# A change to a kernel

A Trainium2 kernel in raw Bass. Each change is traced through the code before it is run; then its result is given, and at the end why.

## The inputs

From the reference program:

~~~python
kernel_name = 'mk_seq_postln_d1_jaxref_r8_615207'
_drawn_inputs = setup_inputs
def setup_inputs(seed: int=0):
    np.random.seed(seed)
    _w = jnp.asarray
    def _L0_attn_setup():
        import jax, jax.numpy as jnp
        import numpy as np
        from jax import lax
        D_MODEL = 128
        N_HEADS = 8
        D_HEAD = 64
        D_INNER = N_HEADS * D_HEAD
        B, T = (4, 512)
        LN_EPS = 1e-05
        NORM_EPS = 1e-12
        key = jax.random.key(seed)
        ks = jax.random.split(key, 6)
        s_proj = (2.0 / (D_MODEL + D_INNER)) ** 0.5
        x = jax.random.normal(ks[0], (B, T, D_MODEL), jnp.float32)
        Wq = jax.random.normal(ks[1], (D_MODEL, D_INNER), jnp.float32) * s_proj
        Wk = jax.random.normal(ks[2], (D_MODEL, D_INNER), jnp.float32) * s_proj
        Wv = jax.random.normal(ks[3], (D_MODEL, D_INNER), jnp.float32) * s_proj
        Wa = jax.random.normal(ks[4], (D_MODEL, D_INNER), jnp.float32) * s_proj
        ba = jnp.full((D_INNER,), 3.0, jnp.float32)
        Wo = jax.random.normal(ks[5], (D_INNER, D_MODEL), jnp.float32) * s_proj
        gamma = jnp.ones((D_MODEL,), jnp.float32)
        beta = jnp.zeros((D_MODEL,), jnp.float32)
        return {'x': x, 'Wq': Wq, 'Wk': Wk, 'Wv': Wv, 'Wa': Wa, 'ba': ba, 'Wo': Wo, 'gamma': gamma, 'beta': beta}
    _L0_attn_in = _L0_attn_setup()
    def _L0_ffn_setup():
        import jax, jax.numpy as jnp
        import numpy as np
        H = 128
        F = 512
        E = 8
        K = 2
        B, S = (2, 128)
        key = jax.random.key(seed)
        k0, k1, k2, k3, k4 = jax.random.split(key, 5)
        s = 0.02
        x = jax.random.normal(k0, (B, S, H), dtype=jnp.float32)
        Wr = jax.random.normal(k1, (E, H), dtype=jnp.float32) * s
        W1 = jax.random.normal(k2, (E, H, F), dtype=jnp.float32) * s
        W3 = jax.random.normal(k3, (E, H, F), dtype=jnp.float32) * s
        W2 = jax.random.normal(k4, (E, F, H), dtype=jnp.float32) * s
        return {'x': x, 'Wr': Wr, 'W1': W1, 'W2': W2, 'W3': W3}
    _L0_ffn_in = _L0_ffn_setup()
    _d = {'L0_attn_x': _L0_attn_in['x'], 'L0_attn_Wq': _L0_attn_in['Wq'], 'L0_attn_Wk': _L0_attn_in['Wk'], 'L0_attn_Wv': _L0_attn_in['Wv'], 'L0_attn_Wa': _L0_attn_in['Wa'], 'L0_attn_ba': _L0_attn_in['ba'], 'L0_attn_Wo': _L0_attn_in['Wo'], 'L0_attn_gamma': _L0_attn_in['gamma'], 'L0_attn_beta': _L0_attn_in['beta'], 'L0_ffn_Wr': _L0_ffn_in['Wr'], 'L0_ffn_W1': _L0_ffn_in['W1'], 'L0_ffn_W2': _L0_ffn_in['W2'], 'L0_ffn_W3': _L0_ffn_in['W3']}
    _x0 = _d['L0_attn_x']
    _d['L0_attn_x'] = jax.random.normal(jax.random.fold_in(jax.random.key(seed), 1), (16, 256, 128), dtype=_x0.dtype)
    del _x0
    return _d
def setup_inputs(seed=0):
    import zlib
    import numpy as np
    out = dict(_drawn_inputs(seed))
    spreads = {'L0_attn_ba': (3.0, 0.2), 'L0_attn_gamma': (1.0, 0.2), 'L0_attn_beta': (0.0, 0.1)}
    factors = {'L0_ffn_Wr': 7.781, 'L0_ffn_W1': 6.858, 'L0_ffn_W2': 6.834, 'L0_ffn_W3': 6.823}
    for name, (base, spread) in spreads.items():
        noise = np.random.default_rng([zlib.crc32(name.encode()), seed]).standard_normal(out[name].shape)
        drawn = base * np.exp(spread * noise) if base else spread * noise
        out[name] = jnp.asarray(drawn.astype(out[name].dtype))
    for name, factor in factors.items():
        out[name] = (out[name] * factor).astype(out[name].dtype)
    return out
~~~

## The kernel

This version passes the check below. Parts that the changes do not touch are left out, as marked.

~~~python
import math
from contextlib import ExitStack
import concourse.bass as bass
import concourse.mybir as mybir
P = 128
F32 = mybir.dt.float32
I32 = mybir.dt.int32
U32 = mybir.dt.uint32
ALU = mybir.AluOpType
ACT = mybir.ActivationFunctionType
AXIS = mybir.AxisListType
LN_EPS = 1e-5
# ... lines 13 to 17 left out
def at_least(eng, sem, count):
    if isinstance(count, int) and count <= 0:
        return
    eng.wait_ge(sem, count)
def build(nc, x, wq, wk, wv, wa, ba_t, wo, gamma, beta, wr_t, w1, w2, w3, out):
    B, T, D = x.shape
    DI = wq.shape[1]
    G = DI // P
    HG = 2
    H = G * HG
    DH = DI // H
    E, _, F = w1.shape
    FC = F // P
    NT = B * T
    TPB = T // P
    NTILES = NT // P
    BLK = 512
# ... lines 35 to 40 stand in the diff
        def sb(name, shape, dt=F32):
            return ctx.enter_context(nc.sbuf_tensor(name, shape, dt))
        def sem(name):
            return ctx.enter_context(nc.semaphore(name))
        x_sb = sb("x_sb", [P, NTILES, D])
        y_sb = sb("y_sb", [P, NTILES, D])
# ... lines 47 to 52 left out
        w1_sb = sb("w1_sb", [P, E, F])
        w3_sb = sb("w3_sb", [P, E, F])
        w2_sb = sb("w2_sb", [P, E, FC, D])
# ... lines 56 to 59 left out
        ident = sb("ident", [P, P])
        causal = sb("causal", [P, 3 * P])
        head_sel = sb("head_sel", [P, G, H])
        keep = sb("keep", [P, G, T])
        eps_sb = sb("eps_sb", [P, 1])
        log_scale = sb("log_scale", [P, 1])
# ... lines 66 to 71 stand in the diff
        s_x = sem("x_loaded")
        s_w = sem("attention_weights_loaded")
        s_wm = sem("expert_weights_loaded")
        s_id0 = sem("ident_zeroed")
        s_id = sem("ident_ready")
# ... lines 77 to 82 stand in the diff
        s_xh = sem("ln0_normalised")
        s_xt = sem("ln0_transposed")
# ... lines 85 to 94 left out
        y_done, rng_done = sem("y_done"), sem("rng_done")
        xs_done, lc_raw, lc_done = sem("xs_done"), sem("lc_raw"), sem("lc_done")
# ... lines 97 to 102 stand in the diff
            nc.vector.tensor_tensor(var[:], st[:, :, 2], st[:, :, 5], ALU.add).then_inc(done, 1)
            dve.wait_ge(done, base + 3)
            nc.vector.tensor_scalar(mean[:], mean[:], 0.5, None, ALU.mult).then_inc(done, 1)
            nc.vector.scalar_tensor_tensor(tmp[:], tmp[:], 0.25, tmp[:], ALU.mult, ALU.mult).then_inc(done, 1)
            dve.wait_ge(done, base + 5)
            nc.vector.scalar_tensor_tensor(var[:], var[:], 1.0 / D, tmp[:], ALU.mult, ALU.add).then_inc(done, 1)
        with nc.Block() as block, ExitStack() as c0:
            xh = c0.enter_context(nc.sbuf_tensor("xh", [P, 2, TB, D], F32))
# ... lines 111 to 113 left out
            pT = [c0.enter_context(nc.psum_tensor(f"pT{i}", [P, BLK], F32)) for i in range(2)]
            @block.sync
            def _(sp):
                for n in range(4):
                    k = NTILES // 4
                    sp.dma_start(x_sb[:, n * k:(n + 1) * k, :], x_d[:, n * k:(n + 1) * k, :]).then_inc(s_x, 16)
                sp.dma_start(w1_sb[:], w1.rearrange("e h f -> h e f")).then_inc(s_wm, 16)
                sp.dma_start(w2_sb[:], w2.rearrange("e (c p) h -> p e c h", p=P)).then_inc(s_wm, 16)
            @block.scalar
            def _(act):
# ... lines 124 to 137 left out
                def write_xn(n, p):
                    act.wait_ge(s_xt, n + 1)
                    nc.scalar.activation(xnT[:, bass.ds(n * BLK, BLK)], pT[p][:], ACT.Identity,
                                         scale=gamma_sb[:, 0:1], bias=beta_sb[:, 0:1]).then_inc(s_xn, 1)
# ... lines 142 to 145 left out
            def _(pool):
                nc.gpsimd.memset(ident[:], 0.0).then_inc(s_id0, 1)
                nc.gpsimd.memset(causal[:], 1.0).then_inc(s_const0, 1)
                nc.gpsimd.memset(head_sel[:], 1.0).then_inc(s_const0, 1)
                nc.gpsimd.memset(ones_col[:], 1.0).then_inc(s_const0, 1)
                nc.gpsimd.memset(keep[:], 1.0).then_inc(s_const0, 1)
# ... lines 152 to 161 stand in the diff
                                            base=0, pattern=[[1, P]], channel_multiplier=-1).then_inc(s_const, 1)
                nc.gpsimd.affine_select(out=head_sel[:], in_=head_sel[:], compare_op=ALU.is_ge, fill=0.0,
                                        base=0, pattern=[[P, G], [-DH, H]],
                                        channel_multiplier=1).then_inc(s_const, 1)
                pool.wait_ge(s_const, 3)
                nc.gpsimd.affine_select(out=head_sel[:], in_=head_sel[:], compare_op=ALU.is_ge, fill=0.0,
# ... lines 168 to 175 stand in the diff
                with dve.Fori(0, NTILES // TB) as j:
                    for t in range(TB):
                        nc.vector.bn_stats(st0[:, bass.ds(j * TB + t, 1), :].rearrange("p a s -> p (a s)"),
                                           x_sb[:, bass.ds(j * TB + t, 1), :].rearrange("p a d -> p (a d)")
# ... lines 180 to 198 left out
                def transpose(n, p):
                    at_least(pe, s_xn, n - 1)
                    pe.wait_ge(s_xh, TB * (n + 1))
                    for t in range(TB):
                        mm = nc.tensor.transpose(pT[p][:, t * P:(t + 1) * P], xh[:, p, t, :], ident[:])
                    mm.then_inc(s_xt, 1)
# ... lines 205 to 209 left out
        with nc.Block() as block, ExitStack() as c1:
            def sb1(name, shape):
                return c1.enter_context(nc.sbuf_tensor(name, shape, F32))
            def ps1(name, shape):
                return c1.enter_context(nc.psum_tensor(name, shape, F32))
# ... lines 215 to 236 left out
            def rows(loop_engine, step):
# ... lines 238 to 243 left out
                step(B - 1, 1)
            def is_last(i):
                return isinstance(i, int) and i == B - 1
            @block.tensor
# ... lines 248 to 254 stand in the diff
                                              start=True, stop=True)
                    return mm
                def gates_q_k(b):
                    at_least(pe, kd_done, b)
# ... lines 259 to 263 left out
                def v_norms(b, p):
                    pe.wait_ge(qd_done, b + 1)
                    pe.wait_ge(xs_done, b + 1)
                    for n in range(TPB):
                        mm = nc.tensor.matmul(pV[:, n, :], xs[:, p, n * P:(n + 1) * P], wv_sb[:],
# ... lines 269 to 305 left out
                def project_out(b):
                    pe.wait_ge(o_copied, 2 * b + 2)
                    pe.wait_ge(masked, H * b + H - 1)
                    for n in range(TPB):
                        for g in range(G):
                            mm = nc.tensor.matmul(pY[:, n, :], ob[:, g, n * P:(n + 1) * P], wo_sb[:, g, :],
# ... lines 312 to 315 left out
                def step(i, p):
                    if not is_last(i):
                        gates_q_k(i + 1)
                    scores(i, p, 0)
                    scores(i, p, 1)
                    for h in range(H):
                        values(i, p, h)
                        if h + 2 < H:
                            scores(i, p, h + 2)
                    if not is_last(i):
                        v_norms(i + 1, 1 - p)
                    project_out(i)
# ... lines 328 to 334 stand in the diff
                    act.wait_ge(e_done, b + 1)
                    nc.scalar.activation(sp[:], sp[:], ACT.Ln, bias=1.0).then_inc(sp_done, 1)
# ... lines 337 to 361 left out
                def step(i, p):
                    if not is_last(i):
                        gates(i + 1)
                        squares(i + 1)
                        decays(i + 1)
                    copy_out(i, 0)
                    copy_out(i, 1)
                    if not is_last(i):
                        norms(i + 1)
                rows(act, step)
            @block.gpsimd
            def _(pool):
                pool.wait_ge(s_xn, NBLK)
                def prepare(b, p):
# ... lines 376 to 378 left out
                    at_least(pool, ek_done, b)
                    at_least(pool, rng_done, b)
                    nc.gpsimd.tensor_tensor(lc[:], lsum[:], lsum[:, :, P - 1:P].to_broadcast([P, G, T]),
                                            ALU.subtract).then_inc(lc_raw, 1)
# ... lines 383 to 389 stand in the diff
                    dve.wait_ge(z_ready, b + 1)
                    at_least(dve, l_done, b)
                    for g in range(G):
                        nc.vector.tensor_scalar(sp[:, g, :], pA[:, g, :], ba_sb[:, g:g + 1], GATE_FLOOR,
# ... lines 394 to 477 left out
            def _(pe):
                pe.wait_ge(s_fl, 3)
                nc.tensor.matmul(pF[0:1, 0:1], flag_f[:, 0:1], ones_col[:], start=True, stop=True).then_inc(s_flag_sum, 1)
            @block.vector
            def _(dve):
                dve.wait_ge(s_flag_sum, 1)
                nc.vector.tensor_copy(flag_i[0:1, :], pF[0:1, 0:1]).then_inc(s_flag, 1)
        with nc.Block() as block, ExitStack() as c3:
            def sb3(name, shape):
                return c3.enter_context(nc.sbuf_tensor(name, shape, F32))
# ... lines 488 to 510 left out
            def _(pool):
                with out_of_range(pool):
                    nc.gpsimd.memset(same_head[:], 0.0).then_inc(g_const, 1)
                    nc.gpsimd.memset(window[:], 0.0).then_inc(g_const, 1)
                    pool.wait_ge(g_const, 2)
                    for hh in range(HG):
                        r = slice(hh * DH, hh * DH + DH)
                        nc.gpsimd.memset(same_head[r, r], 1.0).then_inc(g_const, 1)
                        nc.gpsimd.memset(window[r, DH * (1 + hh):DH * (1 + hh) + 1], 1.0).then_inc(g_const, 1)
# ... lines 520 to 567 left out
            def _(dve):
                with out_of_range(dve):
                    dve.wait_ge(g_const, 2 + 2 * HG)
                    with dve.Fori(0, B) as b:
# ... lines 572 to 604 left out
                        nc.vector.scalar_tensor_tensor(y_sb[:, bass.ds(TPB * b, TPB), :], x_sb[:, bass.ds(TPB * b, TPB), :],
                                                       2.0, py[:, 0:TPB * D].rearrange("p (n d) -> p n d", n=TPB),
                                                       ALU.mult, ALU.add).then_inc(g_y_done, 1)
# ... lines 608 to 777 stand in the diff
    import numpy as np
# ... lines 779 to 792 left out
    shape = tuple(inputs["L0_attn_x"].shape)
# ... lines 794 to 797 left out
~~~

## The check

Each version is built for the chip and then run in the instruction-level simulator with its race detector on. The run must end, and the outputs must be finite and agree with the reference within bounds. A version can fail by a data race, a semaphore race, a deadlock, NaN or inf, wrong values, a read of memory that it has not written, or a refusal by the build. The simulator fills memory that was never written with NaN and refuses most reads of bytes that still belong to an earlier tile.

## Change 1, to the kernel above

~~~diff
--- before.py
+++ after.py
@@ -35,6 +35,17 @@
     TB = BLK // P
     NBLK = NT // BLK
     GT = G * T
+    TOPK = 2
+    ROW = D + 2
+    PART = NT + P
+    EMPTY_ROW = E * PART
+    NROWS = EMPTY_ROW + P
+    NSLOT = TOPK * NTILES + E
+    CONSTS = 13
+    TABLE = 19
+    EXP_LN_SET = 6
+    rows_d = nc.dram_tensor("expert_rows", [NROWS, ROW], F32).ap()
+    sum_d = nc.dram_tensor("token_sums", [NT + P, D], F32).ap()
     x_d = x.rearrange("b t d -> (b t) d").rearrange("(n p) d -> p n d", p=P)
     out_d = out.rearrange("b t d -> (b t) d").rearrange("(n p) d -> p n d", p=P)
     with ExitStack() as ctx:
@@ -66,6 +77,25 @@
         ones_col = sb("ones_col", [P, 1])
         iota8 = sb("iota8", [P, E])
         iota_i = sb("iota_i", [P, E], I32)
+        earlier = sb("earlier", [P, P])
+        all_ones = sb("all_ones", [P, P])
+        first_row = sb("first_row", [P, E])
+        next_row = sb("next_row", [P, E])
+        token_i = sb("token_i", [P, NTILES + 1], I32)
+        lane_f = sb("lane_f", [P, 1])
+        expert_no = sb("expert_no", [P, E])
+        ones8 = sb("ones8", [P, E])
+        tile_no = sb("tile_no", [P, NSLOT])
+        tile_edge = sb("tile_edge", [P, NSLOT])
+        table_i = sb("table_i", [P, NSLOT], I32)
+        lane_i = sb("lane_i", [P, 1], I32)
+        empty = sb("empty", [P, ROW])
+        pad_f, pad_i = sb("pad_f", [P, E]), sb("pad_i", [P, E], I32)
+        count, ntile, tiles_to, tiles_from = (sb(n, [P, E]) for n in ("count", "ntile", "tiles_to", "tiles_from"))
+        full = sb("full", [P, E, NTILES])
+        mine, work = sb("mine", [P, NSLOT, E]), sb("work", [P, NSLOT, E])
+        slot_tab = sb("slot_tab", [P, NSLOT])
+        expert_i, row_i = sb("expert_i", [P, NSLOT], I32), sb("row_i", [P, NSLOT], I32)
         rng_sb = sb("rng_sb", [P, B, G, 2])
         flag_f = sb("flag_f", [P, 1])
         flag_i = sb("flag_i", [P, 1], I32)
@@ -77,6 +107,8 @@
         s_const0 = sem("constants_filled")
         s_const = sem("constants_ready")
         s_iota = sem("iota_written")
+        s_fill, s_sum0, s_sent, s_turn = sem("empty_rows_filled"), sem("sums_started"), sem("rows_sent"), sem("pool_turn")
+        m_first, m_pad, m_table = sem("m_first"), sem("m_pad"), sem("m_table")
         s_bn = sem("ln0_stats")
         s_ag = sem("ln0_aggregated")
         s_rs = sem("ln0_rstd")
@@ -97,6 +129,10 @@
         s_fl = sem("flag_steps")
         s_flag_sum = sem("flag_sum")
         s_flag = sem("flag_ready")
+        def load_table(number):
+            nc.scalar.add_instruction(mybir.InstLoadActFuncSet(
+                act_func_set_id=number, name=nc.get_next_instruction_name(),
+                engine=mybir.EngineType.Activation, ins=[], outs=[]))
         def join_halves(dve, st, mean, var, tmp, done, base):
             nc.vector.tensor_tensor(mean[:], st[:, :, 1], st[:, :, 4], ALU.add).then_inc(done, 1)
             nc.vector.tensor_tensor(tmp[:], st[:, :, 1], st[:, :, 4], ALU.subtract).then_inc(done, 1)
@@ -152,10 +188,17 @@
                 nc.gpsimd.memset(eps_sb[:], LN_EPS).then_inc(s_const0, 1)
                 nc.gpsimd.memset(log_scale[:], 0.5 * math.log(SS_SCALE)).then_inc(s_const0, 1)
                 nc.gpsimd.iota(iota_i[:], pattern=[[1, E]], base=-E, channel_multiplier=0).then_inc(s_iota, 1)
+                nc.gpsimd.memset(earlier[:], 1.0).then_inc(s_const0, 1)
+                nc.gpsimd.memset(all_ones[:], 1.0).then_inc(s_const0, 1)
+                nc.gpsimd.memset(ones8[:], 1.0).then_inc(s_const0, 1)
+                nc.gpsimd.memset(empty[:], 0.0).then_inc(s_const0, 1)
+                nc.gpsimd.iota(token_i[:], pattern=[[P, NTILES + 1]], base=0, channel_multiplier=1).then_inc(s_iota, 1)
+                nc.gpsimd.iota(table_i[:], pattern=[[1, NSLOT]], base=0, channel_multiplier=0).then_inc(s_iota, 1)
+                nc.gpsimd.iota(lane_i[:], pattern=[[0, 1]], base=0, channel_multiplier=1).then_inc(s_iota, 1)
                 pool.wait_ge(s_id0, 1)
                 nc.gpsimd.affine_select(out=ident[:], in_=ident[:], compare_op=ALU.not_equal, fill=1.0,
                                         base=0, pattern=[[-1, P]], channel_multiplier=1).then_inc(s_id, 1)
-                pool.wait_ge(s_const0, 6)
+                pool.wait_ge(s_const0, 10)
                 for c in (0, 2):
                     tri = causal[:, c * P:(c + 1) * P]
                     nc.gpsimd.affine_select(out=tri, in_=tri, compare_op=ALU.is_ge, fill=0.0,
@@ -168,8 +211,21 @@
                                         base=DH - 1, pattern=[[-P, G], [DH, H]],
                                         channel_multiplier=-1).then_inc(s_const, 1)
                 nc.gpsimd.memset(keep[:, :, 0:1], 0.0).then_inc(s_const, 1)
-                pool.wait_ge(s_iota, 1)
+                nc.gpsimd.affine_select(out=earlier[:], in_=earlier[:], compare_op=ALU.is_ge, fill=0.0,
+                                        base=-1, pattern=[[1, P]], channel_multiplier=-1).then_inc(s_const, 1)
+                pool.wait_ge(s_iota, 4)
                 nc.gpsimd.tensor_copy(iota8[:], iota_i[:]).then_inc(s_const, 1)
+                nc.gpsimd.tensor_copy(tile_no[:], table_i[:]).then_inc(s_const, 1)
+                nc.gpsimd.tensor_copy(lane_f[:], lane_i[:]).then_inc(s_const, 1)
+                nc.gpsimd.tensor_copy(empty[:, D + 1:D + 2].bitcast(I32), token_i[:, NTILES:NTILES + 1]).then_inc(s_const, 1)
+                pool.wait_ge(s_const, 10)
+                nc.gpsimd.tensor_scalar(expert_no[:], iota8[:], float(E), None, ALU.add).then_inc(s_const, 1)
+                nc.gpsimd.tensor_scalar(tile_edge[:], tile_no[:], float(P), None, ALU.mult).then_inc(s_const, 1)
+                pool.wait_ge(s_const, 12)
+                nc.gpsimd.tensor_scalar(first_row[:], expert_no[:], float(PART), None, ALU.mult).then_inc(s_const, 1)
+                pool.wait_ge(s_const, 13)
+                nc.gpsimd.dma_start(rows_d[EMPTY_ROW:NROWS, :], empty[:]).then_inc(s_fill, 16)
+                nc.gpsimd.dma_start(sum_d[NT:NT + P, :], empty[:, 0:D]).then_inc(s_fill, 16)
             @block.vector
             def _(dve):
                 dve.wait_ge(s_x, 16 * 4)
@@ -248,7 +304,7 @@
             def _(pe):
                 pe.wait_ge(s_xn, NBLK)
                 pe.wait_ge(s_w, 16 * 9)
-                pe.wait_ge(s_const, 6)
+                pe.wait_ge(s_const, CONSTS)
                 def project(dst, w, b):
                     for g in range(G):
                         mm = nc.tensor.matmul(dst[:, g, :], w[:, g * P:(g + 1) * P], xnT[:, bass.ds(b * T, T)],
@@ -328,7 +384,7 @@
                 rows(pe, step)
             @block.scalar
             def _(act):
-                nc.scalar.add_instruction(mybir.InstLoadActFuncSet(act_func_set_id=6, name=nc.get_next_instruction_name(), engine=mybir.EngineType.Activation, ins=[], outs=[]))
+                load_table(EXP_LN_SET)
                 def gates(b):
                     act.wait_ge(z_done, G * (b + 1))
                     nc.scalar.activation(sp[:], sp[:], ACT.Exp, scale=-1.0).then_inc(e_done, 1)
@@ -383,7 +439,7 @@
                 rows(pool, prepare)
             @block.vector
             def _(dve):
-                dve.wait_ge(s_const, 6)
+                dve.wait_ge(s_const, CONSTS)
                 dve.wait_ge(s_x, 16 * 4)
                 flat = "p g t -> p (g t)"
                 def gate_logits(b):
@@ -608,170 +664,352 @@
         with nc.Block() as block, ExitStack() as c4:
             def sb4(name, shape, dt=F32):
                 return c4.enter_context(nc.sbuf_tensor(name, shape, dt))
-            st = sb4("st", [P, TB, 6])
-            mean, var, tmp, rs = (sb4(n, [P, TB]) for n in ("mean", "var", "tmp", "rs"))
-            x1 = sb4("x1", [P, TB, D])
-            x1T = sb4("x1T", [P, BLK])
-            probs, pr2, oh1, oh2, tie = (sb4(n, [P, TB, E]) for n in ("probs", "pr2", "oh1", "oh2", "tie"))
-            comb = sb4("comb", [P, TB, E])
-            low, top, wsum = sb4("low", [P, TB]), sb4("top", [P, 2, TB]), sb4("wsum", [P, TB])
-            sg = sb4("sg", [P, 2, BLK])
-            hid = sb4("hid", [P, 2, FC, BLK])
-            acc = sb4("acc", [P, TB, D])
-            fin = sb4("fin", [P, TB, D])
-            pT = c4.enter_context(nc.psum_tensor("e_pT", [P, BLK], F32))
-            pL = c4.enter_context(nc.psum_tensor("e_pL", [P, 512], F32))
-            pG = [c4.enter_context(nc.psum_tensor(f"e_pG{i}", [P, BLK], F32)) for i in range(2)]
-            pU = [c4.enter_context(nc.psum_tensor(f"e_pU{i}", [P, BLK], F32)) for i in range(2)]
-            pD = [c4.enter_context(nc.psum_tensor(f"e_pD{i}", [P, TB, D], F32)) for i in range(2)]
-            logits = pL[:, 0:TB * E].rearrange("p (t e) -> p t e", t=TB)
-            m_bn, m_join, m_rs, m_x1 = sem("m_bn"), sem("m_join"), sem("m_rs"), sem("m_x1")
+            st = sb4("st", [P, TPB, 6])
+            mean, var, tmp, rs = (sb4(n, [P, TPB]) for n in ("mean", "var", "tmp", "rs"))
+            stage = sb4("stage", [P, 2, TOPK, TPB, ROW])
+            slot_i = sb4("slot_i", [P, 2, TOPK, TPB], I32)
+            x1T = sb4("x1T", [P, T])
+            probs, pr2, tie, rank = (sb4(n, [P, TPB, E]) for n in ("probs", "pr2", "tie", "rank"))
+            chosen = sb4("chosen", [P, TOPK, TPB, E])
+            both = sb4("both", [P, TPB, E])
+            low, wsum, top = sb4("low", [P, TPB]), sb4("wsum", [P, TPB]), sb4("top", [P, TOPK, TPB])
+            slot_e, slot_f = sb4("slot_e", [P, TOPK, TPB, E]), sb4("slot_f", [P, TOPK, TPB])
+            pT = c4.enter_context(nc.psum_tensor("r_pT", [P, 512], F32))
+            pL = c4.enter_context(nc.psum_tensor("r_pL", [P, 512], F32))
+            pR = c4.enter_context(nc.psum_tensor("r_pR", [P, 512], F32))
+            logits = pL[:, 0:TPB * E].rearrange("p (t e) -> p t e", t=TPB)
+            before = pR[:, 0:TPB * E].rearrange("p (t e) -> p t e", t=TPB)
+            total = pR[:, TPB * E:(TPB + 1) * E]
+            m_bn, m_join, m_rs, m_x1, m_x1b = sem("m_bn"), sem("m_join"), sem("m_rs"), sem("m_x1"), sem("m_x1b")
             m_xt, m_x1T, m_logits, m_exp, m_route = sem("m_xt"), sem("m_x1T"), sem("m_logits"), sem("m_exp"), sem("m_route")
-            gu_ready, silu_done, hid_done = sem("gu_ready"), sem("silu_done"), sem("hid_done")
-            down_ready, added = sem("down_ready"), sem("added")
-            m_fin, m_out, m_fin_w, m_comb = sem("m_fin"), sem("m_out"), sem("m_weights"), sem("m_comb")
-            EC = E * FC
-            ROUTE = 18
-            def blocks(eng, step):
-                step(0)
-                with eng.Fori(1, NBLK) as n:
-                    step(n)
+            m_both, m_ranks, m_slots = sem("m_both"), sem("m_ranks"), sem("m_slots")
+            ROUTE = 25
+            def routed_rows(eng, step):
+                step(0, 0)
+                step(1, 1)
+                with eng.Fori(1, B // 2) as j:
+                    step(2 * j, 0)
+                    step(2 * j + 1, 1)
             @block.sync
             def _(sp):
-                def step(n):
-                    sp.wait_ge(m_fin, TB * (n + 1))
-                    sp.dma_start(out_d[:, bass.ds(n * TB, TB), :], fin[:]).then_inc(m_out, 16)
-                blocks(sp, step)
-                sp.wait_ge(m_out, 16 * NBLK)
+                def step(b, p):
+                    sp.wait_ge(m_x1, TPB * (b + 1))
+                    sp.dma_start(sum_d[bass.ds(b * T, T), :].rearrange("(n p) d -> p n d", p=P),
+                                 stage[:, p, 0, :, 0:D]).then_inc(s_sum0, 16)
+                routed_rows(sp, step)
+                sp.wait_ge(s_sum0, 16 * B)
             @block.tensor
             def _(pe):
-                pe.wait_ge(s_wm, 48)
-                def step(n):
-                    pe.wait_ge(m_x1, TB * (n + 1))
-                    for t in range(TB):
-                        mm = nc.tensor.transpose(pT[:, t * P:(t + 1) * P], x1[:, t, :], ident[:])
+                def step(b, p):
+                    pe.wait_ge(m_x1, TPB * (b + 1))
+                    for t in range(TPB):
+                        mm = nc.tensor.transpose(pT[:, t * P:(t + 1) * P], stage[:, p, 0, t, 0:D], ident[:])
                     mm.then_inc(m_xt, 1)
-                    pe.wait_ge(m_x1T, n + 1)
-                    for t in range(TB):
+                    pe.wait_ge(m_x1T, b + 1)
+                    for t in range(TPB):
                         mm = nc.tensor.matmul(logits[:, t, :], x1T[:, t * P:(t + 1) * P], wr_sb[:], start=True, stop=True)
                     mm.then_inc(m_logits, 1)
-                    def up(e, c):
-                        m = EC * n + FC * e + c
-                        at_least(pe, silu_done, m - 1)
-                        at_least(pe, hid_done, m - 1)
-                        k = (FC * e + c) % 2
-                        nc.tensor.matmul(pG[k][:], w1_sb[:, e, c * P:(c + 1) * P], x1T[:], start=True, stop=True)
-                        nc.tensor.matmul(pU[k][:], w3_sb[:, e, c * P:(c + 1) * P], x1T[:], start=True,
-                                         stop=True).then_inc(gu_ready, 1)
-                    def down(e):
-                        pe.wait_ge(hid_done, EC * n + FC * (e + 1))
-                        at_least(pe, added, TB * (E * n + e - 1))
-                        for t in range(TB):
-                            for c in range(FC):
-                                mm = nc.tensor.matmul(pD[e % 2][:, t, :], hid[:, e % 2, c, t * P:(t + 1) * P],
-                                                      w2_sb[:, e, c, :], start=c == 0, stop=c == FC - 1)
-                        mm.then_inc(down_ready, 1)
-                    for e in range(E):
-                        for c in range(FC):
-                            up(e, c)
-                            if c == 1 and e > 0:
-                                down(e - 1)
-                    down(E - 1)
-                blocks(pe, step)
+                    pe.wait_ge(m_both, b + 1)
+                    for t in range(TPB):
+                        for u in range(t + 1):
+                            nc.tensor.matmul(before[:, t, :], earlier[:] if u == t else all_ones[:], both[:, u, :],
+                                             start=u == 0, stop=u == t)
+                    for u in range(TPB):
+                        mm = nc.tensor.matmul(total, all_ones[:], both[:, u, :], start=u == 0, stop=u == TPB - 1)
+                    mm.then_inc(m_ranks, 1)
+                routed_rows(pe, step)
             @block.scalar
             def _(act):
-                def step(n):
-                    def rstd(k):
-                        act.wait_ge(m_join, 6 * (2 * n + k + 1))
-                        nc.scalar.activation(rs[:], var[:], ACT.Ln, bias=eps_sb[:, 0:1]).then_inc(m_rs, 1)
-                        act.wait_ge(m_rs, 2 * (2 * n + k) + 1)
-                        nc.scalar.activation(rs[:], rs[:], ACT.Exp, scale=-0.5).then_inc(m_rs, 1)
-                    rstd(0)
-                    act.wait_ge(m_xt, n + 1)
-                    nc.scalar.copy(x1T[:], pT[:]).then_inc(m_x1T, 1)
-                    act.wait_ge(m_route, ROUTE * n + 2)
+                load_table(EXP_LN_SET)
+                def step(b, p):
+                    act.wait_ge(m_join, 6 * (b + 1))
+                    nc.scalar.activation(rs[:], var[:], ACT.Ln, bias=eps_sb[:, 0:1]).then_inc(m_rs, 1)
+                    act.wait_ge(m_rs, 2 * b + 1)
+                    nc.scalar.activation(rs[:], rs[:], ACT.Exp, scale=-0.5).then_inc(m_rs, 1)
+                    act.wait_ge(m_xt, b + 1)
+                    nc.scalar.copy(x1T[:], pT[:, 0:T]).then_inc(m_x1T, 1)
+                    nc.scalar.copy(stage[:, p, 1, :, 0:D], stage[:, p, 0, :, 0:D]).then_inc(m_x1b, 1)
+                    act.wait_ge(m_route, ROUTE * b + 2)
                     nc.scalar.activation(probs[:], probs[:], ACT.Exp).then_inc(m_exp, 1)
-                    for m in range(EC):
-                        act.wait_ge(gu_ready, EC * n + m + 1)
-                        at_least(act, hid_done, EC * n + m - 1)
-                        nc.scalar.activation(sg[:, m % 2, :], pG[m % 2][:], ACT.Silu).then_inc(silu_done, 1)
-                    rstd(1)
-                blocks(act, step)
+                routed_rows(act, step)
+            @block.gpsimd
+            def _(pool):
+                def step(b, p):
+                    pool.wait_ge(m_slots, 2 * (b + 1))
+                    pool.sem_inc(s_turn, 1)
+                    for t in range(TPB):
+                        for k in range(TOPK):
+                            nc.gpsimd.indirect_dma_start(
+                                out=rows_d[:, :], out_offset=bass.IndirectOffsetOnAxis(ap=slot_i[:, p, k, t:t + 1], axis=0),
+                                in_=stage[:, p, k, t, :], in_offset=None).then_inc(s_sent, 16)
+                pool.wait_ge(s_fill, 32)
+                routed_rows(pool, step)
+                pool.wait_ge(m_pad, 2)
+                for e in range(E):
+                    nc.gpsimd.indirect_dma_start(
+                        out=rows_d[:, :], out_offset=bass.IndirectOffsetOnAxis(ap=pad_i[:, e:e + 1], axis=0),
+                        in_=empty[:], in_offset=None).then_inc(s_sent, 16)
+                pool.wait_ge(s_sent, 16 * (TOPK * NTILES + E))
             @block.vector
             def _(dve):
-                steps = "p t e -> p (t e)"
-                def step(n):
-                    def statistics(src, k):
-                        for t in range(TB):
-                            nc.vector.bn_stats(st[:, t, :], src(t)).then_inc(m_bn, 1)
-                        dve.wait_ge(m_bn, TB * (2 * n + k + 1))
-                        join_halves(dve, st, mean, var, tmp, m_join, 6 * (2 * n + k))
-                        dve.wait_ge(m_rs, 2 * (2 * n + k + 1))
+                def step(b, p):
                     def of_y(t):
-                        return y_sb[:, bass.ds(n * TB + t, 1), :].rearrange("p a d -> p (a d)")
-                    statistics(of_y, 0)
-                    for t in range(TB):
-                        nc.vector.tensor_scalar(x1[:, t, :], of_y(t), mean[:, t:t + 1], rs[:, t:t + 1],
+                        return y_sb[:, bass.ds(b * TPB + t, 1), :].rearrange("p a d -> p (a d)")
+                    for t in range(TPB):
+                        nc.vector.bn_stats(st[:, t, :], of_y(t)).then_inc(m_bn, 1)
+                    dve.wait_ge(m_bn, TPB * (b + 1))
+                    join_halves(dve, st, mean, var, tmp, m_join, 6 * b)
+                    dve.wait_ge(m_rs, 2 * (b + 1))
+                    at_least(dve, s_sent, 16 * TOPK * TPB * (b - 1))
+                    at_least(dve, s_sum0, 16 * (b - 1))
+                    for t in range(TPB):
+                        nc.vector.tensor_scalar(stage[:, p, 0, t, 0:D], of_y(t), mean[:, t:t + 1], rs[:, t:t + 1],
                                                 ALU.subtract, ALU.mult).then_inc(m_x1, 1)
                     did = [0]
                     def then(ins):
                         did[0] += 1
                         ins.then_inc(m_route, 1)
-                        dve.wait_ge(m_route, ROUTE * n + did[0])
+                        dve.wait_ge(m_route, ROUTE * b + did[0])
                     def over(v):
-                        return v.unsqueeze(2).to_broadcast([P, TB, E])
-                    idx = iota8[:].unsqueeze(1).to_broadcast([P, TB, E])
-                    dve.wait_ge(m_logits, n + 1)
+                        return v.unsqueeze(2).to_broadcast([P, TPB, E])
+                    idx = iota8[:].unsqueeze(1).to_broadcast([P, TPB, E])
+                    dve.wait_ge(m_logits, b + 1)
                     then(nc.vector.tensor_reduce(low[:], logits, AXIS.X, ALU.max))
                     then(nc.vector.tensor_tensor(probs[:], logits, over(low[:]), ALU.subtract))
-                    dve.wait_ge(m_exp, n + 1)
+                    dve.wait_ge(m_exp, b + 1)
                     then(nc.vector.tensor_reduce(low[:], probs[:], AXIS.X, ALU.add))
                     then(nc.vector.reciprocal(low[:], low[:]))
                     then(nc.vector.tensor_tensor(probs[:], probs[:], over(low[:]), ALU.mult))
                     cur = probs
-                    for k, oh in ((0, oh1), (1, oh2)):
+                    for k in range(TOPK):
                         then(nc.vector.tensor_reduce(top[:, k, :], cur[:], AXIS.X, ALU.max))
                         then(nc.vector.tensor_tensor(tie[:], cur[:], over(top[:, k, :]), ALU.is_equal))
                         then(nc.vector.tensor_tensor(tie[:], tie[:], idx, ALU.mult))
                         then(nc.vector.tensor_reduce(low[:], tie[:], AXIS.X, ALU.min))
-                        then(nc.vector.tensor_tensor(oh[:], idx, over(low[:]), ALU.is_equal))
+                        then(nc.vector.tensor_tensor(chosen[:, k], idx, over(low[:]), ALU.is_equal))
                         if k == 0:
-                            then(nc.vector.scalar_tensor_tensor(pr2[:], oh1[:], -2.0, probs[:], ALU.mult, ALU.add))
+                            then(nc.vector.scalar_tensor_tensor(pr2[:], chosen[:, 0], -2.0, probs[:], ALU.mult, ALU.add))
                             cur = pr2
+                    nc.vector.tensor_tensor(both[:], chosen[:, 0], chosen[:, 1], ALU.add).then_inc(m_both, 1)
                     then(nc.vector.tensor_tensor(wsum[:], top[:, 0, :], top[:, 1, :], ALU.add))
                     then(nc.vector.reciprocal(wsum[:], wsum[:]))
-                    nc.vector.tensor_tensor(top[:], top[:], wsum[:].unsqueeze(1).to_broadcast([P, 2, TB]), ALU.mult).then_inc(m_fin_w, 1)
-                    dve.wait_ge(m_fin_w, 3 * n + 1)
-                    nc.vector.tensor_tensor(oh1[:], oh1[:], over(top[:, 0, :]), ALU.mult).then_inc(m_fin_w, 1)
-                    nc.vector.tensor_tensor(oh2[:], oh2[:], over(top[:, 1, :]), ALU.mult).then_inc(m_fin_w, 1)
-                    dve.wait_ge(m_fin_w, 3 * n + 3)
-                    nc.vector.tensor_tensor(comb[:], oh1[:], oh2[:], ALU.add).then_inc(m_comb, 1)
-                    dve.wait_ge(m_comb, n + 1)
+                    then(nc.vector.tensor_tensor(stage[:, p, :, :, D], top[:], wsum[:].unsqueeze(1).to_broadcast([P, TOPK, TPB]),
+                                                 ALU.mult))
+                    then(nc.vector.tensor_copy(stage[:, p, :, :, D + 1].bitcast(I32),
+                                               token_i[:, bass.ds(b * TPB, TPB)].unsqueeze(1).to_broadcast([P, TOPK, TPB])))
+                    dve.wait_ge(m_ranks, b + 1)
+                    then(nc.vector.tensor_tensor(rank[:], before, next_row[:].unsqueeze(1).to_broadcast([P, TPB, E]), ALU.add))
+                    then(nc.vector.tensor_tensor(next_row[:], next_row[:], total, ALU.add))
+                    for k in range(TOPK):
+                        then(nc.vector.tensor_tensor(slot_e[:, k], chosen[:, k], rank[:], ALU.mult))
+                    then(nc.vector.tensor_reduce(slot_f[:].rearrange("p k t -> p (k t)"),
+                                                 slot_e[:].rearrange("p k t e -> p (k t) e"), AXIS.X, ALU.add))
                     assert did[0] == ROUTE, did
-                    def add(e):
-                        dve.wait_ge(down_ready, E * n + e + 1)
-                        src = x1 if e == 0 else acc
-                        at_least(dve, added, TB * (E * n + e))
-                        for t in range(TB):
-                            nc.vector.scalar_tensor_tensor(acc[:, t, :], pD[e % 2][:, t, :], comb[:, t, e:e + 1],
-                                                           src[:, t, :], ALU.mult, ALU.add).then_inc(added, 1)
-                    for m in range(EC):
-                        e, c = divmod(m, FC)
-                        dve.wait_ge(silu_done, EC * n + m + 1)
-                        if c == 0 and (not isinstance(n, int) or e >= 2):
-                            dve.wait_ge(down_ready, E * n + e - 1)
-                        nc.vector.tensor_tensor(hid[:, e % 2, c, :], pU[m % 2][:], sg[:, m % 2, :],
-                                                ALU.mult).then_inc(hid_done, 1)
-                        if c == 3 and e > 0:
-                            add(e - 1)
-                    add(E - 1)
-                    dve.wait_ge(added, TB * E * (n + 1))
-                    statistics(lambda t: acc[:, t, :], 1)
-                    at_least(dve, m_out, 16 * n)
+                    dve.wait_ge(m_x1b, b + 1)
+                    nc.vector.tensor_copy(slot_i[:, p], slot_f[:]).then_inc(m_slots, 2)
+                dve.wait_ge(s_const, CONSTS)
+                nc.vector.tensor_copy(next_row[:], first_row[:]).then_inc(m_first, 1)
+                dve.wait_ge(m_first, 1)
+                routed_rows(dve, step)
+                dve.wait_ge(m_route, ROUTE * B)
+                nc.vector.tensor_tensor(pad_f[:], next_row[:], lane_f[:].to_broadcast([P, E]), ALU.add).then_inc(m_pad, 1)
+                dve.wait_ge(m_pad, 1)
+                nc.vector.tensor_copy(pad_i[:], pad_f[:]).then_inc(m_pad, 1)
+                done = [0]
+                def then(ins):
+                    done[0] += 1
+                    ins.then_inc(m_table, 1)
+                    dve.wait_ge(m_table, done[0])
+                then(nc.vector.tensor_tensor(count[:], next_row[:], first_row[:], ALU.subtract))
+                then(nc.vector.tensor_tensor(full[:], count[:].unsqueeze(2).to_broadcast([P, E, NTILES]),
+                                             tile_edge[:, 0:NTILES].unsqueeze(1).to_broadcast([P, E, NTILES]), ALU.is_gt))
+                then(nc.vector.tensor_reduce(ntile[:], full[:], AXIS.X, ALU.add))
+                then(nc.vector.tensor_tensor_scan(tiles_to[:], ones8[:], ntile[:], 0.0, ALU.mult, ALU.add))
+                then(nc.vector.tensor_tensor(tiles_from[:], tiles_to[:], ntile[:], ALU.subtract))
+                num = tile_no[:].unsqueeze(2).to_broadcast([P, NSLOT, E])
+                def each(v):
+                    return v.unsqueeze(1).to_broadcast([P, NSLOT, E])
+                then(nc.vector.tensor_tensor(mine[:], num, each(tiles_from[:]), ALU.is_ge))
+                then(nc.vector.tensor_tensor(work[:], num, each(tiles_to[:]), ALU.is_ge))
+                then(nc.vector.tensor_tensor(mine[:], mine[:], work[:], ALU.subtract))
+                then(nc.vector.tensor_tensor(work[:], mine[:], each(expert_no[:]), ALU.mult))
+                then(nc.vector.tensor_reduce(slot_tab[:], work[:], AXIS.X, ALU.add))
+                then(nc.vector.tensor_copy(expert_i[:], slot_tab[:]))
+                then(nc.vector.tensor_tensor(work[:], num, each(tiles_from[:]), ALU.subtract))
+                then(nc.vector.tensor_scalar(work[:], work[:], float(P), None, ALU.mult))
+                then(nc.vector.tensor_tensor(work[:], work[:], each(first_row[:]), ALU.add))
+                then(nc.vector.tensor_scalar(work[:], work[:], float(EMPTY_ROW), None, ALU.subtract))
+                then(nc.vector.tensor_tensor(work[:], work[:], mine[:], ALU.mult))
+                then(nc.vector.tensor_reduce(slot_tab[:], work[:], AXIS.X, ALU.add))
+                then(nc.vector.tensor_scalar(slot_tab[:], slot_tab[:], float(EMPTY_ROW), None, ALU.add))
+                then(nc.vector.tensor_copy(row_i[:], slot_tab[:]))
+        with nc.Block() as block, ExitStack() as c5:
+            def sb5(name, shape, dt=F32):
+                return c5.enter_context(nc.sbuf_tensor(name, shape, dt))
+            def ps5(name, shape):
+                return c5.enter_context(nc.psum_tensor(name, shape, F32))
+            xt = sb5("xt", [P, 4, ROW])
+            xT = sb5("xT", [P, 2, P])
+            sg = sb5("sg", [P, 2, F])
+            hid = sb5("hid", [P, 2, F])
+            hT = sb5("hT", [P, 2, FC, P])
+            yt = sb5("yt", [P, 2, D])
+            to_i = sb5("to_i", [P, 2], I32)
+            pX = [ps5(f"pX{i}", [P, 512]) for i in range(2)]
+            pG = [ps5(f"pG{i}", [P, F]) for i in range(2)]
+            pU = [ps5(f"pU{i}", [P, F]) for i in range(2)]
+            pH = ps5("pH", [P, FC, P])
+            pD = ps5("pD", [P, 512])
+            t_xt, t_xT, t_gate, t_up = sem("t_xt"), sem("t_xT"), sem("t_gate"), sem("t_up")
+            t_load = [sem(f"t_load{i}") for i in range(4)]
+            t_silu, t_hid, t_ht, t_hT, t_down, t_y = sem("t_silu"), sem("t_hid"), sem("t_ht"), sem("t_hT"), sem("t_down"), sem("t_y")
+            t_to, t_added = sem("t_to"), sem("t_added")
+            def tiles(eng, step):
+                for j in range(4):
+                    step(j, j, 1)
+                with eng.Fori(1, NSLOT // 4 - 1) as q:
+                    for r in range(4):
+                        step(4 * q + r, r, q + 1)
+                for r in range(4):
+                    step(NSLOT - 4 + r, r, NSLOT // 4)
+            def has_next(j):
+                return not isinstance(j, int) or j < NSLOT - 1
+            @block.sync
+            def _(sp):
+                sp.wait_ge(m_table, TABLE)
+                def step(j, r, turn):
+                    row = sp.value_load(row_i[0:1, bass.ds(j, 1)], min_val=0, max_val=NROWS - P)
+                    at_least(sp, t_y, 3 * (j - 3))
+                    sp.dma_start(xt[:, r, :], rows_d[bass.ds(row, P), :]).then_inc(t_load[r], 16)
+                tiles(sp, step)
+            @block.tensor
+            def _(pe):
+                pe.wait_ge(s_wm, 48)
+                pe.wait_ge(m_table, TABLE)
+                def gate(j, r, turn):
+                    e = pe.value_load(expert_i[0:1, bass.ds(j, 1)], min_val=0, max_val=E - 1)
+                    p = r % 2
+                    pe.wait_ge(t_load[r], 16 * turn)
+                    at_least(pe, t_xT, j - 1)
+                    nc.tensor.transpose(pX[p][:, 0:P], xt[:, r, 0:D], ident[:]).then_inc(t_xt, 1)
+                    pe.wait_ge(t_xT, j + 1)
+                    at_least(pe, t_silu, j - 1)
+                    nc.tensor.matmul(pG[p][:], xT[:, p, :], w1_sb[:, bass.ds(e, 1), :].rearrange("p a f -> p (a f)"),
+                                     start=True, stop=True).then_inc(t_gate, 1)
+                def up(j, r):
+                    e = pe.value_load(expert_i[0:1, bass.ds(j, 1)], min_val=0, max_val=E - 1)
+                    p = r % 2
+                    at_least(pe, t_hid, j - 1)
+                    nc.tensor.matmul(pU[p][:], xT[:, p, :], w3_sb[:, bass.ds(e, 1), :].rearrange("p a f -> p (a f)"),
+                                     start=True, stop=True).then_inc(t_up, 1)
+                def turn_hidden(j, r):
+                    pe.wait_ge(t_hid, j + 1)
+                    at_least(pe, t_hT, j)
+                    for c in range(FC):
+                        mm = nc.tensor.transpose(pH[:, c, :], hid[:, r % 2, c * P:(c + 1) * P], ident[:])
+                    mm.then_inc(t_ht, 1)
+                def down(j, r):
+                    e = pe.value_load(expert_i[0:1, bass.ds(j, 1)], min_val=0, max_val=E - 1)
+                    pe.wait_ge(t_hT, j + 1)
+                    at_least(pe, t_y, 3 * j)
+                    for c in range(FC):
+                        mm = nc.tensor.matmul(pD[:, 0:D], hT[:, r % 2, c, :],
+                                              w2_sb[:, bass.ds(e, 1), c, :].rearrange("p a d -> p (a d)"),
+                                              start=c == 0, stop=c == FC - 1)
+                    mm.then_inc(t_down, 1)
+                gate(0, 0, 1)
+                up(0, 0)
+                def step(j, r, turn):
+                    nxt = (r + 1) % 4
+                    if has_next(j):
+                        gate(j + 1, nxt, turn if r < 3 else turn + 1)
+                    turn_hidden(j, r)
+                    if has_next(j):
+                        up(j + 1, nxt)
+                    down(j, r)
+                tiles(pe, step)
+            @block.scalar
+            def _(act):
+                def copy_x(j, r):
+                    act.wait_ge(t_xt, j + 1)
+                    at_least(act, t_up, j - 1)
+                    nc.scalar.copy(xT[:, r % 2, :], pX[r % 2][:, 0:P]).then_inc(t_xT, 1)
+                copy_x(0, 0)
+                def step(j, r, turn):
+                    act.wait_ge(t_gate, j + 1)
+                    at_least(act, t_hid, j - 1)
+                    nc.scalar.activation(sg[:, r % 2, :], pG[r % 2][:], ACT.Silu).then_inc(t_silu, 1)
+                    if has_next(j):
+                        copy_x(j + 1, (r + 1) % 4)
+                tiles(act, step)
+            @block.vector
+            def _(dve):
+                def step(j, r, turn):
+                    p = r % 2
+                    dve.wait_ge(t_silu, j + 1)
+                    dve.wait_ge(t_up, j + 1)
+                    at_least(dve, t_ht, j - 1)
+                    nc.vector.tensor_tensor(hid[:, p, :], pU[p][:], sg[:, p, :], ALU.mult).then_inc(t_hid, 1)
+                    dve.wait_ge(t_ht, j + 1)
+                    at_least(dve, t_down, j - 1)
+                    nc.vector.tensor_copy(hT[:, p], pH[:]).then_inc(t_hT, 1)
+                    dve.wait_ge(t_down, j + 1)
+                    at_least(dve, t_added, 16 * (j - 1))
+                    nc.vector.tensor_scalar(yt[:, p, :], pD[:, 0:D], xt[:, r, D:D + 1], None, ALU.mult).then_inc(t_y, 1)
+                    nc.vector.tensor_copy(to_i[:, p:p + 1], xt[:, r, D + 1:D + 2].bitcast(I32)).then_inc(t_y, 2)
+                tiles(dve, step)
+            @block.gpsimd
+            def _(pool):
+                def step(j, r, turn):
+                    p = r % 2
+                    pool.wait_ge(t_y, 3 * (j + 1))
+                    at_least(pool, t_added, 16 * j)
+                    pool.sem_inc(s_turn, 1)
+                    nc.gpsimd.indirect_dma_start(
+                        out=sum_d[:, :], out_offset=bass.IndirectOffsetOnAxis(ap=to_i[:, p:p + 1], axis=0),
+                        in_=yt[:, p, :], in_offset=None, compute_op=ALU.add).then_inc(t_added, 16)
+                pool.wait_ge(s_sum0, 16 * B)
+                tiles(pool, step)
+                pool.wait_ge(t_added, 16 * NSLOT)
+        with nc.Block() as block, ExitStack() as c6:
+            def sb6(name, shape, dt=F32):
+                return c6.enter_context(nc.sbuf_tensor(name, shape, dt))
+            fx = sb6("fx2", [P, NTILES, D])
+            fo = sb6("fo2", [P, 4, TB, D])
+            fst = sb6("fst2", [P, TB, 6])
+            fmean, fvar, ftmp, frs = (sb6(n + "2", [P, TB]) for n in ("fmean", "fvar", "ftmp", "frs"))
+            f_load = [sem(f"f_load{n}") for n in range(NBLK)]
+            f_bn, f_join, f_rs, f_fo, f_out = sem("f_bn"), sem("f_join"), sem("f_rs"), sem("f_fo"), sem("f_out")
+            @block.sync
+            def _(sp):
+                sum_v = sum_d[0:NT, :].rearrange("(n p) d -> p n d", p=P)
+                for n in range(NBLK):
+                    sp.dma_start(fx[:, n * TB:(n + 1) * TB, :], sum_v[:, n * TB:(n + 1) * TB, :]).then_inc(f_load[n], 16)
+                for n in range(NBLK):
+                    sp.wait_ge(f_fo, TB * (n + 1))
+                    sp.dma_start(out_d[:, n * TB:(n + 1) * TB, :], fo[:, n % 4]).then_inc(f_out, 16)
+                sp.wait_ge(f_out, 16 * NBLK)
+            @block.scalar
+            def _(act):
+                load_table(EXP_LN_SET)
+                for n in range(NBLK):
+                    act.wait_ge(f_join, 6 * (n + 1))
+                    nc.scalar.activation(frs[:], fvar[:], ACT.Ln, bias=eps_sb[:, 0:1]).then_inc(f_rs, 1)
+                    act.wait_ge(f_rs, 2 * n + 1)
+                    nc.scalar.activation(frs[:], frs[:], ACT.Exp, scale=-0.5).then_inc(f_rs, 1)
+            @block.vector
+            def _(dve):
+                for n in range(NBLK):
+                    dve.wait_ge(f_load[n], 16)
                     for t in range(TB):
-                        nc.vector.tensor_scalar(fin[:, t, :], acc[:, t, :], mean[:, t:t + 1], rs[:, t:t + 1],
-                                                ALU.subtract, ALU.mult).then_inc(m_fin, 1)
-                blocks(dve, step)
+                        nc.vector.bn_stats(fst[:, t, :], fx[:, n * TB + t, :]).then_inc(f_bn, 1)
+                    dve.wait_ge(f_bn, TB * (n + 1))
+                    join_halves(dve, fst, fmean, fvar, ftmp, f_join, 6 * n)
+                    dve.wait_ge(f_rs, 2 * (n + 1))
+                    at_least(dve, f_out, 16 * (n - 3))
+                    for t in range(TB):
+                        nc.vector.tensor_scalar(fo[:, n % 4, t, :], fx[:, n * TB + t, :], fmean[:, t:t + 1], frs[:, t:t + 1],
+                                                ALU.subtract, ALU.mult).then_inc(f_fo, 1)
 _INS = ["L0_attn_x", "L0_attn_Wq", "L0_attn_Wk", "L0_attn_Wv", "L0_attn_Wa", "L0_attn_ba", "L0_attn_Wo",
         "L0_attn_gamma", "L0_attn_beta", "L0_ffn_Wr", "L0_ffn_W1", "L0_ffn_W2", "L0_ffn_W3"]
 def kernel(**inputs):
~~~

### Trace

1. Hunks in order.
   - Hunk 1: sizes TOPK..EXP_LN_SET, and DRAM `rows_d` and `sum_d`.
   - Hunk 2: constant, table and index tiles in SBUF.
   - Hunk 3: semaphores `s_fill`, `s_sum0`, `s_sent`, `s_turn`, `m_first`, `m_pad`, `m_table`.
   - Hunk 4: `load_table`.
   - Hunks 5-6: Pool builds the constants and fills the empty rows.
   - Hunks 7-9: `CONSTS` waits and the table load.
   - Hunk 10: the dense expert block is replaced by routing (c4, 3 PSUM banks), expert tiles (c5, 8 banks) and the final norm (c6).

2. Sizes. B=16, T=256, D=128, so NT=4096, NTILES=32, TPB=2, TB=4, NBLK=8. PART=4224, EMPTY_ROW=33792, NROWS=33920, NSLOT=72. An expert holds at most 4096 rows and its padding ends at offset 4223, inside PART. The sum of ceil(count/128) over 8 experts is below 72, so the slots suffice.

3. Constant counts. `s_const0`: six old memsets plus `earlier`, `all_ones`, `ones8`, `empty` make 10, matching the wait. `s_iota` reaches 4. `s_const`: 2 causal, 2 head_sel, keep, `earlier` = 6. Four copies make 10, `expert_no` and `tile_edge` 12, `first_row` 13. Each wait (10, 12, 13) needs every increment before it. `CONSTS = 13` agrees.

4. Do the integers survive in fp32 tiles? `.bitcast(I32)` copies int32 to int32 with values up to 4223, exact below 2^24. Only columns `0:D` go through ScalarE and the transposes, and DMA moves raw bytes. Column D+1 of `empty` is NT+p, and column D is 0, so padding adds zero to dump rows.

5. Ranks. `earlier` is 1 where i - p - 1 >= 0, so the matmul counts lower partitions. For t=1, u=0 uses `all_ones` and u=1 uses `earlier`. The groups in bank pR run one after another, and each opens with start. A start clears bits but keeps data, so finished sums stay. `next_row` gains `total` only after `rank` has been waited for.

6. ROUTE: 2 + 3 + 5 + 1 + 5 = 16. Then wsum, reciprocal, weights, token, rank, next_row, two slot_e and the reduce make 25. ScalarE's wait at `ROUTE * b + 2` falls after the subtraction. TABLE: counting the `then` calls gives 19. Scan state = 1*state + ntile gives the running total. Unused slots give expert 0 and row 33792, within the `value_load` bounds.

7. c4 buffers without DMA. `x1T` is rewritten after `m_xt` of b+1, and that transpose follows b's logits, since VectorE waited on `m_logits`. `stage[:, p, 1]` is complete before `m_slots` through `dve.wait_ge(m_x1b, b + 1)`. `both` is rewritten only after `m_ranks`. Nothing is unordered here.

8. c4 buffers read by DMA. VectorE writes `stage[:, p, 0, t, 0:D]` for block b after `at_least(dve, s_sent, 16 * TOPK * TPB * (b - 1))` and `at_least(dve, s_sum0, 16 * (b - 1))`. At b=2 the numbers are 64 and 16. The intent is that block 0's four scatters and its store have finished with stage half 0.

9. Can other increments meet those values? Pool's step 1 waits only for `m_slots` 4 and then issues four more scatters with `.then_inc(s_sent, 16)`. It has not waited for `s_sent`. VectorE raises `m_slots` to 4 at the end of block 1, just before block 2. So up to eight scatters share `s_sent`, able to raise it to 128, while VectorE waits for 64. The Trainium skill's page on DMA says each of up to 16 engines posts its own +1 when its share lands. It adds that two DMAs in flight on one semaphore can pass a wait early, and that each in-flight slot needs its own. Block 1's parts could supply counts missing from block 0.

10. Does another wait close this? Through `m_x1b` and `m_ranks` VectorE learns only of engine work. No wait for full completion stands before the final `pool.wait_ge(s_sent, 16 * (TOPK * NTILES + E))`. A shared Pool queue does not close it either, because the same page says DMAs on one queue are not ordered in completion. The race stays open.

11. `s_sum0` has the same form. SP issues block 1's store after `m_x1` reaches 4, with no wait on block 0's store. VectorE's wait for 16 in block 2 can be met by either. In c6, `at_least(dve, f_out, 16 * (n - 3))` at n=4 waits for 16 while stores 0 to 3 may all be in flight.

12. Contrast in c5. `t_load` has four semaphores, and each slot's reload waits `t_y >= 3(j-3)`, so each has one load in flight. For j=3, PE's gate(4, 0, 2) waits for 32; in the last group turn=18 gives 288. Adds are serial through `at_least(pool, t_added, 16 * j)`, so VectorE's `16 * (j - 1)` is exact.

13. c5 deadlock check. gate(j+1) needs silu j-1 and copy_x(j+1). copy_x(j+1) needs up(j-1), issued earlier. turn_hidden(j) needs hid j, which needs up(j), issued in step j-1. down(j) needs t_y 3j. At j=0, j=36 and j=71 every producer is upstream. PSUM is 2+2+2+1+1 = 8 banks, which fits.

14. Scatter targets. Ranks are unique, padding starts at `next_row`, and dump tokens NT+p are unique inside a tile, so no index repeats in one DMA. Loads of `rows_d` follow the full `s_sent` wait and the block's end.

15. Increments of 2 on `m_slots` and `t_y`: the Trainium skill's overview names 1 for compute semaphores, so a builder refusal is a small risk. The totals per step, 2 and 3, match their waits. SBUF growth is about 9 KiB; the attention block's tiles are left out, so no total can be formed.

16. Weighing. Arithmetic, counts and table logic hold. The open places are the partial waits on `s_sent`, `s_sum0` and `f_out` with several DMAs in flight. The first met is in c4 at block 2. The likely report is a semaphore race. If the detector takes one queue's completions as ordered, the version would pass.

Verdict before the run: it fails with a semaphore race (chance of passing: 42 in 100).

### Result

The version failed with a semaphore race.

~~~text
SemaphoreRace: DVE (I-2792) waits for semaphore $110 rows_sent >= 64, which can be met by Pool (I-2501) (incremented it to 16), Pool (I-2504) (incremented it to 32), Pool (I-2507) (incremented it to 48), Pool (I-2510) (incremented it to 64) and also by Pool (I-2515) (incremented it to 80), Pool (I-2518) (incremented it to 96), Pool (I-2521) (incremented it to 112), Pool (I-2524) (incremented it to 128): on hardware the wait may pass after either.
~~~

## Trying a fix

Steps 9 to 11 found this fault. In DVE's wait for `rows_sent >= 64`, block 0's scatters supply 16 to 64 and block 1's supply 80 to 128. The repair counts each `stage` half separately. `s_sum0` and `f_out` have the same slip and get semaphores per half and per `fo` slot.

~~~diff
--- before.py
+++ after.py
@@ -108,5 +108,7 @@
         s_const = sem("constants_ready")
         s_iota = sem("iota_written")
-        s_fill, s_sum0, s_sent, s_turn = sem("empty_rows_filled"), sem("sums_started"), sem("rows_sent"), sem("pool_turn")
+        s_fill, s_turn = sem("empty_rows_filled"), sem("pool_turn")
+        s_sum0 = [sem(f"sums_started{i}") for i in range(2)]
+        s_sent = [sem(f"rows_sent{i}") for i in range(2)]
         m_first, m_pad, m_table = sem("m_first"), sem("m_pad"), sem("m_table")
         s_bn = sem("ln0_stats")
@@ -696,7 +698,8 @@
                     sp.wait_ge(m_x1, TPB * (b + 1))
                     sp.dma_start(sum_d[bass.ds(b * T, T), :].rearrange("(n p) d -> p n d", p=P),
-                                 stage[:, p, 0, :, 0:D]).then_inc(s_sum0, 16)
+                                 stage[:, p, 0, :, 0:D]).then_inc(s_sum0[p], 16)
                 routed_rows(sp, step)
-                sp.wait_ge(s_sum0, 16 * B)
+                for p in range(2):
+                    sp.wait_ge(s_sum0[p], 8 * B)
             @block.tensor
             def _(pe):
@@ -742,5 +745,5 @@
                             nc.gpsimd.indirect_dma_start(
                                 out=rows_d[:, :], out_offset=bass.IndirectOffsetOnAxis(ap=slot_i[:, p, k, t:t + 1], axis=0),
-                                in_=stage[:, p, k, t, :], in_offset=None).then_inc(s_sent, 16)
+                                in_=stage[:, p, k, t, :], in_offset=None).then_inc(s_sent[p], 16)
                 pool.wait_ge(s_fill, 32)
                 routed_rows(pool, step)
@@ -749,6 +752,7 @@
                     nc.gpsimd.indirect_dma_start(
                         out=rows_d[:, :], out_offset=bass.IndirectOffsetOnAxis(ap=pad_i[:, e:e + 1], axis=0),
-                        in_=empty[:], in_offset=None).then_inc(s_sent, 16)
-                pool.wait_ge(s_sent, 16 * (TOPK * NTILES + E))
+                        in_=empty[:], in_offset=None).then_inc(s_sent[e % 2], 16)
+                for p in range(2):
+                    pool.wait_ge(s_sent[p], 8 * (TOPK * NTILES + E))
             @block.vector
             def _(dve):
@@ -761,6 +765,6 @@
                     join_halves(dve, st, mean, var, tmp, m_join, 6 * b)
                     dve.wait_ge(m_rs, 2 * (b + 1))
-                    at_least(dve, s_sent, 16 * TOPK * TPB * (b - 1))
-                    at_least(dve, s_sum0, 16 * (b - 1))
+                    at_least(dve, s_sent[p], 8 * TOPK * TPB * (b - p))
+                    at_least(dve, s_sum0[p], 8 * (b - p))
                     for t in range(TPB):
                         nc.vector.tensor_scalar(stage[:, p, 0, t, 0:D], of_y(t), mean[:, t:t + 1], rs[:, t:t + 1],
@@ -969,5 +973,6 @@
                         out=sum_d[:, :], out_offset=bass.IndirectOffsetOnAxis(ap=to_i[:, p:p + 1], axis=0),
                         in_=yt[:, p, :], in_offset=None, compute_op=ALU.add).then_inc(t_added, 16)
-                pool.wait_ge(s_sum0, 16 * B)
+                for p in range(2):
+                    pool.wait_ge(s_sum0[p], 8 * B)
                 tiles(pool, step)
                 pool.wait_ge(t_added, 16 * NSLOT)
@@ -980,5 +985,6 @@
             fmean, fvar, ftmp, frs = (sb6(n + "2", [P, TB]) for n in ("fmean", "fvar", "ftmp", "frs"))
             f_load = [sem(f"f_load{n}") for n in range(NBLK)]
-            f_bn, f_join, f_rs, f_fo, f_out = sem("f_bn"), sem("f_join"), sem("f_rs"), sem("f_fo"), sem("f_out")
+            f_bn, f_join, f_rs, f_fo = sem("f_bn"), sem("f_join"), sem("f_rs"), sem("f_fo")
+            f_out = [sem(f"f_out{i}") for i in range(4)]
             @block.sync
             def _(sp):
@@ -988,6 +994,7 @@
                 for n in range(NBLK):
                     sp.wait_ge(f_fo, TB * (n + 1))
-                    sp.dma_start(out_d[:, n * TB:(n + 1) * TB, :], fo[:, n % 4]).then_inc(f_out, 16)
-                sp.wait_ge(f_out, 16 * NBLK)
+                    sp.dma_start(out_d[:, n * TB:(n + 1) * TB, :], fo[:, n % 4]).then_inc(f_out[n % 4], 16)
+                for i in range(4):
+                    sp.wait_ge(f_out[i], 4 * NBLK)
             @block.scalar
             def _(act):
@@ -1007,5 +1014,5 @@
                     join_halves(dve, fst, fmean, fvar, ftmp, f_join, 6 * n)
                     dve.wait_ge(f_rs, 2 * (n + 1))
-                    at_least(dve, f_out, 16 * (n - 3))
+                    at_least(dve, f_out[n % 4], 16 * (n // 4))
                     for t in range(TB):
                         nc.vector.tensor_scalar(fo[:, n % 4, t, :], fx[:, n * TB + t, :], fmean[:, t:t + 1], frs[:, t:t + 1],
~~~

For block b, `8 * TOPK * TPB * (b - p)` equals every earlier scatter count on that half; block b's scatters follow through `m_slots`. Stores and `fo` slots likewise have no uncounted increment in flight. The final counts are 576 for each `s_sent`, 128 for each `s_sum0` and 32 for each `f_out`. Five more semaphores are needed. A pass is likely, though the expert tiles and final norm may hide a second fault that the stopped run never reached. Chance of passing: 77 in 100.

The patched version passed the check.

The run shows that the splits of `s_sent`, `s_sum0` and `f_out` together let the version pass; the patched version was not run on a chip. The patch cures the fault: each partial wait on a split semaphore now counts every increment that can be outstanding on it. Both halves and all four `fo` slots may still be in flight, so it gives up no overlap and costs five semaphores. The `s_sum0` and `f_out` hunks were not tested alone, so neither is proven needed.

## Why change 1 failed

The rule is that a partial wait on DMA increments frees a buffer only if no uncounted increment is unordered with both the wait and the increments it counts. The Trainium skill's DMA page gives the reason: engines post their +1 separately.

Before the change the closing block had one `fin` buffer. VectorE waited for all earlier stores before it wrote `fin`, and the next store needed `m_fin`, so one store was in flight.

A chip could be harmed too: an early pass lets VectorE overwrite rows that a scatter still reads. That corruption was not run.

The trace in hindsight. The forecast was right. Steps 9 and 10 decided it: the first named the semaphore, the block and both counts that the message later gave, and the second rightly refused to lean on the shared Pool queue.

The result settles step 16's doubt whether the detector takes one queue's completions as ordered: for these scatters it does not. The passing run also clears step 15's doubt about increments of 2, which the patched version keeps. The second faults of step 11 were not reported by the failing run. By the code they have the same form, and the patched version has neither, since it uses `s_sum0[p]` and `f_out[n % 4]`.

To carry over. When a wait counts only some of the DMAs on a semaphore, as with double-buffered tiles, check whether an uncounted DMA can already be in flight while the count is awaited. If it can, and it was not itself issued after the counted increments had arrived, the count does not show that the older DMAs finished, even on one queue.
